# A change to a kernel

A Trainium2 kernel in raw Bass. Each change is traced through the code before it is run; then its result is given, and at the end why.

## The inputs

From the reference program:

~~~python
kernel_name = 'mk_vit_tower_d2_tok_img1024_r4_3e6fa6'
~~~

The reference program's inputs, by name, type and shape:

~~~text
x: float32 [16, 3, 112, 112]
L0_tok_W: float32 [256, 768]
L0_attn_Wq: float32 [256, 256]
L0_attn_Wk: float32 [256, 256]
L0_attn_Wv: float32 [256, 256]
L0_attn_Wb: float32 [256, 4]
L0_attn_conv_q: float32 [4, 256]
L0_attn_conv_k: float32 [4, 256]
L0_attn_conv_v: float32 [4, 256]
L0_attn_g_rms: float32 [64]
L0_attn_Wo: float32 [256, 256]
L0_attn_ln_g: float32 [256]
L0_attn_ln_b: float32 [256]
L0_ffn_wr: float32 [256, 8]
L0_ffn_br: float32 [8]
L0_ffn_w1: float32 [8, 256, 1024]
L0_ffn_b1: float32 [8, 1024]
L0_ffn_w2: float32 [8, 1024, 256]
L0_ffn_b2: float32 [8, 256]
L1_attn_norm_in_w: float32 [256]
L1_attn_conv_w: float32 [256, 1, 4]
L1_attn_conv_b: float32 [256]
L1_attn_q_w: float32 [256, 1024]
L1_attn_k_w: float32 [256, 1024]
L1_attn_v_w: float32 [256, 1024]
L1_attn_out_w: float32 [1024, 256]
L1_attn_alpha_w: float32 [256, 1024]
L1_attn_alpha_b: float32 [1024]
L1_attn_beta_w: float32 [256, 16]
L1_attn_beta_b: float32 [16]
L1_attn_head_norm_w: float32 [16, 64]
L1_attn_u1_w: float32 [256, 64]
L1_attn_u1_b: float32 [64]
L1_attn_u2_w: float32 [64, 256]
L1_attn_u2_b: float32 [256]
L1_attn_ff_norm_w: float32 [256]
L1_attn_ff_w1: float32 [256, 1024]
L1_attn_ff_w3: float32 [256, 1024]
L1_attn_ff_w2: float32 [1024, 256]
L1_ffn_w1: float32 [1024, 256]
L1_ffn_b1: float32 [1024]
L1_ffn_w2: float32 [256, 1024]
L1_ffn_b2: float32 [256]
~~~

## The kernel

This version passes the check below. Parts that the changes do not touch are left out, as marked.

~~~python
import concourse.bass as bass
from concourse import mybir
from contextlib import ExitStack
F32 = mybir.dt.float32
BF16 = mybir.dt.bfloat16
I32 = mybir.dt.int32
E4M3 = mybir.dt.float8e4
E5M10 = mybir.dt.float16
ALU = mybir.AluOpType
ACT = mybir.ActivationFunctionType
AX = mybir.AxisListType
P = 128
B, T, TP = 16, 49, 64
D, KT = 256, 2
BP, HB = B // 2, B // 2
HN = HB * T
# ... lines 17 to 19 left out
TAPS = 4
# ... lines 21 to 28 left out
for _name, _n in (("convq", 8), ("convk", 8), ("convv", 8), ("g_rms", 1), ("ln_g", 2), ("ln_b", 2),
                  ("norm_in", 2), ("conv_w", 8), ("conv_b", 2), ("alpha_b", 8), ("head_norm", 8),
# ... lines 31 to 35 left out
for _name, _n in (("mean", P), ("pick", 62), ("ident", P), ("tie", E), ("eps5", 1), ("eps6", 1), ("eps11", 1),
# ... lines 37 to 45 left out
def tower(nc, patches, tok_w, qkv0_w, wo0, small_w, moe_w1, moe_w2, moe_b1, moe_b2, rows, params, consts, masks,
          qka_w, v_w, out_w, u2_w, ff_w13, ff_w2, ffn_w1, ffn_w2, out):
    ctx = ExitStack()
    with ctx:
        def sb(name, cols, dt=F32):
            return ctx.enter_context(nc.sbuf_tensor(name, [P, cols], dt))
        def sem(name):
            return ctx.enter_context(nc.semaphore(name))
# ... lines 54 to 61 left out
        Y = sb("Y", KT * B * TP)[:, :].rearrange("p (k b t) -> p k b t", k=KT, b=B)
        work = sb("work", 4 * B * TP)
        WK = work[:, :].rearrange("p (s b t) -> p s b t", s=4, b=B)
        XC, SQ = WK[:, 0:2], WK[:, 2:4]
        sd = sb("sd", 2 * HN)[:, :].rearrange("p (n b t) -> p n b t", n=2, b=HB)
# ... lines 67 to 80 left out
        def at(off, n):
            assert off + n <= AR, (off, n)
            return arena[:, off:off + n]
        PS = ctx.enter_context(nc.psum_tensor("PS", [P, 8, 512], F32))
        def bank(i, p=slice(0, P)):
            return PS[p, i, 0:HN].rearrange("p (b t) -> p b t", b=HB)
        def c(name):
            return con[:, CON[name][0]:CON[name][0] + CON[name][1]]
        def mask(name):
            return msk[:, MASK[name][0]:MASK[name][0] + MASK[name][1]]
        def pcol(name, j=0, p=slice(0, P)):
            return par[p, PAR[name][0] + j:PAR[name][0] + j + 1]
        def half(x, n, t0=0):
            if len(x.shape) == 3:
                return x[:, HB * n:HB * n + HB, t0:t0 + T]
            return x[:, :, HB * n:HB * n + HB, t0:t0 + T]
        def over(x, k):
            return x.unsqueeze(1).broadcast_to([x.shape[0], k] + list(x.shape[1:]))
# ... lines 99 to 127 left out
        MW2 = [w[:, 2048:4096].rearrange("p (f n) -> p f n", f=FT) for w in MW]
        MB1 = [at(18592 + 8 * i, 8) for i in range(NW)]
        MB2 = [at(18592 + 8 * NW + D * i, D) for i in range(NW)]
        ZR = at(24608, NT * D)
        AP1 = at(0, H1 * BP * 2 * T).rearrange("p (h b c t) -> p h b c t", h=H1, b=BP, c=2)
        A1, PT1 = AP1[:, :, :, 0], AP1[:, :, :, 1]
        W1 = at(12544, BP * H1 * DH).rearrange("p (b n) -> p b n", b=BP)
        OT1 = at(0, FT * B * T).rearrange("p (k b t) -> p k b t", k=FT, b=B)
        S0 = 12544 + 8192
# ... lines 137 to 142 stand in the diff
        K_SET = [at(S0 + 4 * BT * i, BT).rearrange("p (b t) -> p b t", b=B) for i in range(NSET)]
        KQ_SET = [at(S0 + 4 * BT * i + BT, 2 * BT).rearrange("p (c b t) -> p c b t", c=2, b=B) for i in range(NSET)]
        FIRST_SET = [at(S0 + 4 * BT * i, 3 * BT).rearrange("p (x n) -> p x n", x=3)[:, 0:3:2] for i in range(NSET)]
        DECAY_SET = [at(S0 + 4 * BT * i + 3 * BT, BT).rearrange("p (b t) -> p b t", b=B) for i in range(NSET)]
        VW = work[:, 2 * big:4 * big].rearrange("p (k n) -> p k n", k=KT)
        OW = at(S0 + 8200 + 6272, FT * D).rearrange("p (f n) -> p f n", f=FT)
        GW = [at(S0 + 12800 + i * KT * 3 * P, KT * 3 * P).rearrange("p (k c n) -> p k c n", k=KT, c=3) for i in range(2)]
        FW13 = at(S0, KT * 2 * 1024).rearrange("p (k c n) -> p k c n", k=KT, c=2)
        FW2 = at(S0 + 4096, FT * D).rearrange("p (f n) -> p f n", f=FT)
# ... lines 152 to 160 left out
        loads = {n: sem("loaded_" + n) for n in (
            "patches0", "patches1", "patches2", "patches3", "patches4", "patches5", "consts", "qkv0", "wo0", "v1", "out_w", "ff13", "ff2", "ffn1", "ffn2")}
        w_loaded = [sem(f"expert_loaded{i}") for i in range(NW)]
        g_loaded = [sem(f"heads_loaded{i}") for i in range(2)]
        out_stored = sem("out_stored")
        zeroed = sem("zeroed")
        fill_ready = sem("fill_ready")
        def spin(n, i):
            for _ in range(n):
                nc.tensor.matmul(PS[:, i, 0:2 * P], fill[:, 0:P], fill, start=True, stop=True)
        def table_ahead(func):
            nc.scalar.activation(sd[:, 1, HB - 1, T - 1:T], fill[:, 0:1], func)
        class Norm:
            s = {n: sem("norm_" + n) for n in
# ... lines 175 to 177 left out
            twin_rooted, twin_inverted, twin_spread = [sem("twin_" + x) for x in ("rooted", "inverted", "spread")]
            count, centres = 0, 0
            def __init__(self, src, dst, eps, center=True, twin=False):
                self.twin, self.spread_bank = twin, 5 if twin else 2
# ... lines 182 to 185 left out
            def pe(self, pe, wait, spare, n_spin=16):
                spin(n_spin, spare)
                if self.center:
                    for n in range(2):
                        wait(pe, n)
                        for k in range(KT):
                            m = nc.tensor.matmul(bank(n), c("mean"), half(self.src[:, k], n),
                                                 start=(k == 0), stop=(k == KT - 1))
                        m.then_inc(self.s["mean_summed"], 1)
                if self.center:
                    spin(10, 7)
                for n in range(2):
                    pe.wait_ge(self.s["squared"], self.v + n + 1)
                    for k in range(KT):
                        for q in range(4):
                            b = HB * n + 2 * q
                            m = nc.tensor.matmul(
                                PS[32 * q:32 * q + 32, 2 + n, 0:2 * T].rearrange("p (b t) -> p b t", b=2),
                                c("mean")[:, 0:32], SQ[:, k, b:b + 2, 0:T], start=(k == 0), stop=(k == KT - 1))
                    m.then_inc(self.s["var_summed"], 1)
                spin(4, 7)
                if self.twin:
                    for n in range(2):
                        pe.wait_ge(self.twin_inverted, n + 1)
                        self.spread_out(n, self.twin_quarters[n]).then_inc(self.twin_spread, 1)
# ... lines 211 to 217 stand in the diff
                                         c("ident")[:, 32 * q:32 * q + 1].broadcast_to([P, P]), quarters,
                                         start=True, stop=True)
                return m
            def act(self, act, wait=None):
                for n in range(2):
                    if wait is not None:
                        wait(act, n)
                    if self.center:
                        act.wait_ge(self.s["centred"], self.vc + n + 1)
                    nc.scalar.activation(half(SQ, n), half(XC if self.center else self.src, n),
                                         ACT.Square).then_inc(self.s["squared"], 1)
                for n in range(2):
                    act.wait_ge(self.s["var_summed"], self.v + n + 1)
                    if self.twin:
                        nc.scalar.activation(self.twin_quarters[n],
                                             PS[:, 2 + n, 0:2 * T].rearrange("p (b t) -> p b t", b=2), ACT.Sqrt,
                                             bias=c("eps11"), scale=1.0 + 1e-6).then_inc(self.twin_rooted, 1)
                    nc.scalar.activation(self.quarters[n],
                                         PS[:, 2 + n, 0:2 * T].rearrange("p (b t) -> p b t", b=2), ACT.Sqrt,
                                         bias=c(self.eps)).then_inc(self.s["rooted"], 1)
            def dve_center(self, dve):
                if self.center:
                    for n in range(2):
                        dve.wait_ge(self.s["mean_summed"], self.vc + n + 1)
                        nc.vector.tensor_tensor(half(XC, n), half(self.src, n), over(bank(n), KT),
# ... lines 243 to 247 left out
            def spread(self, dve, n):
                dve.wait_ge(self.s["spread"], self.v + n + 1)
                return bank(self.spread_bank + n)
            def dve(self, dve):
                self.dve_center(dve)
                self.dve_invert(dve)
                for n in range(2):
                    nc.vector.tensor_tensor(half(self.dst, n), half(XC, n), over(self.spread(dve, n), KT),
                                            ALU.mult).then_inc(self.s["done"], 1)
        def conv(dve, dst, src, name, c0, bias, s, base):
            nc.vector.tensor_scalar(dst, src[:, :, 3:52], pcol(name, c0 + 3), bias, ALU.mult,
                                    *(() if bias is None else (ALU.add,))).then_inc(s, 1)
            for i, j in enumerate((2, 1, 0)):
                dve.wait_ge(s, base + i + 1)
                nc.vector.scalar_tensor_tensor(dst, src[:, :, j:j + T], pcol(name, c0 + j), dst,
                                               ALU.mult, ALU.add).then_inc(s, 1)
        class Delta:
            s = {n: sem("delta_" + n) for n in (
# ... lines 266 to 307 left out
            def pe_sums(self, pe, bank_):
                for m_ in range(4):
                    m = nc.tensor.transpose(PS[:, bank_, m_ * P:(m_ + 1) * P],
                                            ss[:, 2 * m_:2 * m_ + 2].rearrange("p b t -> p (b t)"), c("ident"))
                m.then_inc(self.s["sums_turned"], 1)
            def pe_cols(self, pe, bank_):
                self.wait(pe, "lengths", self.n_lengths)
                nc.tensor.transpose(PS[0:self.S, bank_, 0:P], beta_kk[:, 0:self.S], c("ident"))
                nc.tensor.transpose(PS[0:self.S, bank_, P:2 * P], beta_k[:, 0:self.S], c("ident")) \
                    .then_inc(self.s["cols_turned"], 1)
            def pe_rows(self, pe, g):
                if g >= 4:
                    self.wait(pe, "rows_in", g - 3)
                for r in range(4):
                    m = nc.tensor.transpose(PS[0:self.S, g % 4, r * P:(r + 1) * P],
                                            self.Am[:, :, 1 + 4 * g + r], c("ident"))
                m.then_inc(self.s["turned_in"], 1)
            def dve_lengths(self, dve):
# ... lines 326 to 330 left out
                steps += [
                    lambda: nc.vector.scalar_tensor_tensor(q_eps[:, 0:S], r[:, 0], self.eps, r[:, 0],
                                                           ALU.mult, ALU.mult),
                    lambda: nc.vector.reciprocal(inv_k[:, 0:S], r[:, 1]),
                    lambda: nc.vector.tensor_tensor(beta_k[:, 0:S], beta_tok[:, 0:S], inv_k[:, 0:S], ALU.mult),
                    lambda: nc.vector.tensor_tensor(beta_kk[:, 0:S], beta_k[:, 0:S], inv_k[:, 0:S], ALU.mult),
                    lambda: nc.vector.tensor_scalar(inv_k[:, 0:S], inv_k[:, 0:S], c("second"), None, ALU.mult)]
                for i, step in enumerate(steps):
# ... lines 339 to 347 left out
            def dve_solve(self, dve):
# ... lines 349 to 352 left out
                for g in range(self.NGI):
# ... lines 354 to 356 left out
                    nc.vector.tensor_tensor(
                        self.NS[:, t - BL * k:t - BL * k + 4, :, BL * k:BL * k + nj],
                        PS[0:S, g % 4, :].rearrange("p (r c i) -> p r c i", r=4, c=2)[:, :, :, BL * k:BL * k + nj],
                        bt[:, t:t + 4].broadcast_to([S, 4, 2, nj]), ALU.mult).then_inc(self.s["rows_in"], 1)
# ... lines 361 to 365 left out
                for i in range(BL - 1):
# ... lines 367 to 370 left out
                    nc.vector.tensor_tensor(
                        tmp, self.NS4[:, i + 1:BL, :, i:i + 1].broadcast_to([S, n, 4, i + 1]),
                        self.TS4[:, i:i + 1, :, 0:i + 1].broadcast_to([S, n, 4, i + 1]), ALU.mult) \
# ... lines 374 to 384 left out
            def pe_out(self, pe, ahead=None):
                S = self.S
                for g, (t0, t1) in enumerate(GROUPS):
# ... lines 388 to 392 left out
                    for k in range(2):
                        for r in range(t1 - t0):
                            m = nc.tensor.transpose(PS[:, 2 * (g % 2) + k, r * S:(r + 1) * S],
                                                    self.window(t0 + r, k), c("ident")[0:S, 0:S])
                    m.then_inc(self.s["turned_out"], 1)
            def act_roots(self, act, bank_):
                S = self.S
                self.wait(act, "sums_turned", 1)
                for i in range(2):
                    nc.scalar.activation(
                        root[:, i * S:(i + 1) * S].rearrange("p (h n m) -> p n m h", h=self.nh, n=2),
                        PS[:, bank_, :].rearrange("p (m k n h) -> p k n m h", m=4, k=2, n=2)[:, i, :, :, 0:self.nh],
                        ACT.Sqrt, bias=self.root_bias).then_inc(self.s["rooted"], 1)
# ... lines 406 to 409 left out
            def act_out(self, act, g):
# ... lines 411 to 413 left out
                for k, name in enumerate(("first", "second")):
# ... lines 415 to 426 left out
            def pe_apply(self, pe, between=None):
                n = self.nh // 2
                def turn(j):
                    self.wait(pe, "y_done", j + 1)
                    for q_ in range(2):
                        if j >= 2:
                            self.wait(pe, "y_kept", 2 * (j - 2) + q_ + 1)
                        for b in range(4):
                            m = nc.tensor.transpose(PS[:, 2 * (j % 2) + q_, b * P:(b + 1) * P],
                                                    self.W[:, 4 * q_ + b, j * P:(j + 1) * P], c("ident"))
# ... lines 437 to 486 left out
                def project(f):
                    self.wait(pe, "y_kept", 2 * (f + 1))
                    for u in (0, 2, 1, 3):
                        m = nc.tensor.matmul(bank(4 + u), self.OW[:, f, (u // 2) * P:(u // 2 + 1) * P],
                                             half(self.OT[:, f], u % 2), start=(f == 0), stop=(f == n - 1))
# ... lines 492 to 557 left out
            def dve_apply(self, dve):
                for i in range(1, self.nh + 9):
                    h = i - 1
                    if h < self.nh:
# ... lines 562 to 564 left out
                        nc.vector.tensor_tensor(
                            self.ZT[h % 2], PS[:, 2 + h % 2, :].rearrange("p (b v) -> p b v", b=BP),
                            inv_k[:, h * BP:(h + 1) * BP].unsqueeze(2).broadcast_to([P, BP, DH]),
                            ALU.mult).then_inc(self.s["z_kept"], 1)
# ... lines 569 to 574 left out
                    if 0 <= h < self.nh and h % 2:
# ... lines 576 to 581 left out
                        nc.vector.scalar_tensor_tensor(v, v, 1.0 / DH, self.sums(q_eps, g), ALU.mult, ALU.add) \
# ... lines 583 to 586 left out
            def dve_scale(self, dve, j):
# ... lines 588 to 592 left out
                nc.vector.tensor_tensor(y, y, self.sums(y_var, j).unsqueeze(3).broadcast_to([P, BP, 2, DH]),
                                        ALU.mult).then_inc(self.s["y_done"], 1)
        class WideDelta(Delta):
# ... lines 596 to 605 left out
            def block(self, cc, k):
                s_ = 2 * cc + k
                return slice(32 * s_, 32 * s_ + 32), slice(TP * cc, TP * cc + TP), \
                    c("ident")[TP * cc:TP * cc + TP, TP * cc + BL * k:TP * cc + BL * k + BL]
            def pool_clear(self, pool):
                nc.gpsimd.memset(TS0, 0.0).then_inc(self.s["unit"], 1)
            def pe_cols(self, pe, bank_):
                self.wait(pe, "lengths", self.n_lengths)
                for cc in range(2):
                    for k in range(2):
                        o, r, one_block = self.block(cc, k)
                        for i, x in enumerate((beta_kk, beta_k)):
# ... lines 618 to 634 left out
            def dve_solve(self, dve):
                self.wait(dve, "lengths", self.n_lengths + 1)
                nj = BL - 1
                for n, t in enumerate((slice(1, self.HALF), slice(self.HALF, BL))):
# ... lines 639 to 641 left out
                    nc.vector.tensor_tensor(
                        self.NSw[:, t, 0:nj],
                        PS[:, n, a:a + rows_ * BL].rearrange("p (t j) -> p t j", j=BL)[:, :, 0:nj],
                        self.cols[:, 0, t].unsqueeze(2).broadcast_to([P, rows_, nj]), ALU.mult) \
# ... lines 646 to 650 left out
                for i in range(BL - 1):
# ... lines 652 to 655 left out
                    nc.vector.tensor_tensor(
                        tmp, self.NSw[:, i + 1:BL, i:i + 1].broadcast_to([P, n, i + 1]),
                        self.TSw[:, i:i + 1, BL:BL + i + 1].broadcast_to([P, n, i + 1]), ALU.mult) \
# ... lines 659 to 662 left out
            def pe_out(self, pe):
                S = self.S
                for g, (t0, t1) in enumerate(GROUPS):
# ... lines 666 to 668 left out
                    for r in range(t1 - t0):
                        for cc in range(2):
                            for k in range(2):
                                t = t0 + r
                                if BL * k + t < T:
                                    o, q_, _ = self.block(cc, k)
                                    m = nc.tensor.matmul(PS[q_, 2 * (g % 2) + k, r * S:(r + 1) * S],
                                                         self.TSw[o, t, BL * (1 - k):BL * (1 - k) + TP],
                                                         c("ident")[o, o], start=True, stop=True)
                    m.then_inc(self.s["turned_out"], 1)
        tok_mm, tok_kept = sem("tok_mm"), sem("tok_kept")
        ln_a = Norm(H, X, "eps5")
        proj0, proj0_kept = sem("proj0"), sem("proj0_kept")
        beta0_mm, beta0_kept = sem("beta0_mm"), sem("beta0_kept")
        conv0, silu0 = sem("conv0"), sem("silu0")
        qk_sq, qk_sum, qk_done = [sem("qk0_" + x) for x in ("squared", "summed", "kept")]
        v0_turned, v0_kept = sem("v0_turned"), sem("v0_kept")
        pairs0_mm, pairs0_kept = sem("pairs0_mm"), sem("pairs0_kept")
        delta0 = WideDelta(None, H0, A0, PT0, W0, U0, D0, OT0, None, None, c("eps6"), None, 1e-5,
                       lambda j: pcol("g_rms"), WO0)
        wo_kept = sem("wo_kept")
        ln_b = Norm(Y, Y, "eps5")
        aff, res0 = sem("ln_affine"), sem("residual0")
        ln_c = Norm(H, X, "eps5")
        sc_mm, sc_step, ranks_mm, x_turned, x_kept, cleared, scattered = [sem("route_" + x) for x in (
            "scores", "step", "ranks", "turned", "x_kept", "cleared", "scattered")]
        gathered = [sem(f"answers_gathered{i}") for i in range(BP // 2)]
        stored = [sem(f"answers_stored{i}") for i in range(2)]
        xs_loaded = [sem(f"rows_loaded{i}") for i in range(NT)]
        xt_mm, xt_kept, up_mm, gelu, down_mm, y_kept, y_turned, moe_res = [
            sem("moe_" + x) for x in ("rows_turned", "rows_kept", "up", "gelu", "down", "kept",
# ... lines 700 to 705 stand in the diff
            sem("level_" + x) for x in ("mm", "kept", "kept_act", "moving", "keys", "ends")]
        delta1 = Delta(delta0, H1, A1, PT1, W1, U1, D1, OT1, NS1, TS1, 0.0, 1e-6, 1e-6,
                       lambda j: pcol("head_norm", j), OW)
        gate_mm, gate_act = sem("gate_mm"), sem("gate_act")
        ow_kept = sem("ow_kept")
        rms_ff = Norm(X, None, "eps6", center=False)
        rff = sem("rms_ff_out")
        ff_mm, ff_silu, ff_g, ff_down, ff_res = [sem("ff_" + x) for x in ("mm", "silu", "gated", "down", "res")]
        ln_e = Norm(H, X, "eps5")
        wq_kept, bq_step, l_mm, l_quant, l_down, l_kept, fin = [
            sem("ffn_" + x) for x in ("wq", "bq", "mm", "quantized", "down", "kept", "fin")]
# ... lines 717 to 745 left out
        def place_of(part):
            return {gk: i for i, gk in enumerate([gk for gk in order if part(*gk)])}
        kept_by_dve = place_of(lambda g, k: k <= 3)
        kept_by_act = place_of(lambda g, k: k >= 4)
        moving_of = {}
        for _g, _k in order:
            if _k == 0 or 1 <= _k <= 5:
                moving_of[_g, _k + (_k > 0)] = len(moving_of)
        keys_of = place_of(lambda g, k: k >= 2)
        ends_of = place_of(lambda g, k: 2 <= k <= 5)
        def pieces(x, tau):
            if x == 1 and tau < LAG:
# ... lines 758 to 764 stand in the diff
                    piece[_p] = len(piece)
        summed = {}
        for _g, _k in order:
            if _k == 0:
                summed[_g] = len(summed)
        def one(x):
            return x.rearrange("e p n -> (e p) n") if len(x.shape) == 3 else \
                x.rearrange("e p k n -> (e p) k n") if len(x.shape) == 4 else x
        def pick(g):
# ... lines 774 to 777 left out
        def rep_b(x):
            return x.unsqueeze(1).broadcast_to([P, BP, E])
# ... lines 780 to 785 left out
        route = [
            lambda: tt(sc[:, 0], PS[:, 4, 0:BP * E].rearrange("p (b e) -> p b e", b=BP), rep_b(br_rows), ALU.add),
            lambda: nc.vector.tensor_reduce(scm[:, 0], sc[:, 0], AX.X, ALU.max),
            lambda: tt(sc[:, 1], sc[:, 0], scm[:, 0].unsqueeze(2).broadcast_to([P, BP, E]), ALU.is_equal),
            lambda: tt(sc[:, 2], sc[:, 1], rep_b(c("tie")), ALU.mult),
            lambda: nc.vector.tensor_reduce(scm[:, 1], sc[:, 2], AX.X, ALU.max),
            lambda: tt(sc[:, 3], sc[:, 2], scm[:, 1].unsqueeze(2).broadcast_to([P, BP, E]), ALU.is_equal),
            lambda: ts(sc[:, 3], sc[:, 3], c("valid"), None, ALU.mult),
# ... lines 794 to 798 left out
        route += [
            lambda: tt(c7, sc[:, 5, BP - 1].unsqueeze(2).broadcast_to([P, E, 7]),
                       c("sizes").unsqueeze(1).broadcast_to([P, E, 7]), ALU.is_gt),
            lambda: nc.vector.tensor_reduce(n_tiles, c7, AX.X, ALU.add),
            lambda: nc.vector.tensor_tensor_scan(tiles_upto, c("ones")[:, 0:E], n_tiles, 0.0, ALU.mult, ALU.add),
            lambda: tt(base, tiles_upto, n_tiles, ALU.subtract),
            lambda: ts(base, base, float(P), None, ALU.mult),
            lambda: tt(sc[:, 4], sc[:, 4], sc[:, 5], ALU.add),
            lambda: tt(sc[:, 4], sc[:, 4], rep_b(base), ALU.add),
            lambda: tt(sc[:, 4], sc[:, 4], sc[:, 3], ALU.mult),
            lambda: nc.vector.tensor_reduce(scm[:, 5], sc[:, 4], AX.X, ALU.add),
            lambda: ts(scm[:, 5], scm[:, 5], 1.0, c("valid"), ALU.subtract, ALU.mult),
# ... lines 811 to 813 left out
            lambda: tt(c14, c("tiles").unsqueeze(2).broadcast_to([P, NT, E]),
                       tiles_upto.unsqueeze(1).broadcast_to([P, NT, E]), ALU.is_ge),
# ... lines 816 to 825 left out
        def _(sp):
# ... lines 827 to 863 left out
            for g in range(2, FT):
                sp.wait_ge(g_mm, piece[g - 2, 5] + 1)
# ... lines 866 to 874 left out
            for v in range(4):
                k, n = v // 2, v % 2
                sp.wait_ge(fin, v + 1)
                sp.dma_start(out[k * P:(k + 1) * P].rearrange("d b t -> d (b t)")[:, n * HN:(n + 1) * HN],
                             RES[:, k, HB * n:HB * n + HB].rearrange("p b t -> p (b t)")).then_inc(out_stored, 16)
            sp.wait_ge(out_stored, 64)
        @block.gpsimd
        def _(pool):
            nc.gpsimd.memset(ZR, 0.0).then_inc(zeroed, 1)
            for x in (CV, KQ, VF):
                nc.gpsimd.memset(x, 0.0).then_inc(zeroed, 1)
            for x in (X, Y, ss, A0, PT0):
                nc.gpsimd.memset(x, 0.0).then_inc(zeroed, 1)
            pool.wait_ge(proj0, 12)
            pool.wait_ge(cleared, 16)
# ... lines 890 to 895 stand in the diff
                pool.wait_ge(x_kept, b + 1)
                pool.indirect_dma_start(by_expert, bass.IndirectOffsetOnAxis(scatter_row[:, b:b + 1], 0),
                                        XTOK[:, b], None).then_inc(scattered, 16)
            for i in range(2):
                pool.wait_ge(stored[i], 16 * NT // 2)
            for b in range(BP):
                pool.indirect_dma_start(YG[:, b], None, answers,
                                        bass.IndirectOffsetOnAxis(gather_row[:, b:b + 1], 0)) \
                    .then_inc(gathered[b // 2], 16)
            pool.wait_ge(moe_res, BP)
            nc.gpsimd.memset(at(0, H1 * BP * 2 * T), 0.0).then_inc(zeroed, 1)
            def older_keys(g, k):
# ... lines 908 to 916 left out
                if h == 32:
                    nc.gpsimd.tensor_tensor(K[:, :, 0:1], K[:, :, 0:1], ends[:, :, 16:17], ALU.mult).then_inc(lv_keys, 1)
                    return
                n = 2 if h == 16 else 48 // h
                kb, eb = blocks(K, q)[:, :, 0:n], blocks(ends, q)
                older, end = kb[:, :, :, 0], eb[:, :, 0:n, 1, q - 1:q]
                if q == 1:
                    older, end = older[:, :, :, 0], end[:, :, :, 0]
                else:
                    end = end.broadcast_to([P, B, n, q])
                nc.gpsimd.tensor_tensor(older, older, end, ALU.mult).then_inc(lv_keys, 1)
# ... lines 928 to 934 stand in the diff
                        g, k = at_step(x, tau)
                        if 1 <= k <= 5:
                            older_keys(g, k + 1)
                if tau == TURNED:
                    pool.wait_ge(lv_mm, unit[FT - NSET + 1, 6] + 1)
                    delta1.pool_clear(pool)
            delta1.pool_apply(pool)
        @block.scalar
        def _(act):
# ... lines 944 to 946 left out
            for i, u in enumerate((0, 2, 1, 3)):
                act.wait_ge(tok_mm, i + 1)
                nc.scalar.activation(half(H[:, u // 2], u % 2), bank(u), ACT.Copy).then_inc(tok_kept, 1)
            ln_a.act(act)
            act.wait_ge(zeroed, 2)
            for u in range(12):
                act.wait_ge(proj0, u + 1)
                nc.scalar.activation(CV[:, u // 2, HB * (u % 2):HB * (u % 2) + HB, 3:52], bank(4 + u % 4),
# ... lines 955 to 960 left out
            for j in range(6):
                act.wait_ge(conv0, 4 * (j + 1))
                x = dst0[j][:, :, 0:T]
                nc.scalar.activation(x, x, ACT.Silu).then_inc(silu0, 1)
# ... lines 965 to 976 left out
                nc.scalar.activation(XTOK[:, b], PS[:, b % 4, 0:D], ACT.Copy).then_inc(x_kept, 1)
            for j in range(NT):
                act.wait_ge(w_loaded[j % NW], 64 * (j // NW + 1))
                if j >= 2:
                    act.wait_ge(down_mm, j - 1)
                for f in range(FT):
                    if f % 4 == 0:
                        act.wait_ge(up_mm, 2 * j + f // 4 + 1)
                    nc.scalar.activation(G[:, j % 2, f], PS[:, 4 + 2 * (j % 2) + f // 4, (f % 4) * P:(f % 4 + 1) * P],
# ... lines 986 to 994 stand in the diff
                act.wait_ge(v1_mm, u + 1)
                nc.scalar.activation(W1[:, b, n * 512:(n + 1) * 512], PS[:, value_bank(u), :], ACT.Copy).then_inc(v1_kept, 1)
            def keep_piece(g, u):
                cc, n = u // 2, u % 2
                dst = (KQ_SET[g % NSET][:, 1], K_SET[g % NSET], DECAY_SET[g % NSET])[cc]
                src = bank(piece[g, u] % 3)
                if u == 0:
                    if g >= NSET:
                        act.wait_ge(lv_mm, unit[g - NSET, 6] + 1)
                    if g >= 2:
                        act.wait_ge(g_sum, summed[g - 2] + 1)
                act.wait_ge(g_mm, piece[g, u] + 1)
                if cc < 2:
                    nc.scalar.activation(half(dst, n), src, ACT.Copy).then_inc(g_copied, 1)
                    nc.scalar.activation(half(WK[:, 2 * (g % 2) + cc], n), src, ACT.Square).then_inc(g_kept, 1)
                else:
                    nc.scalar.activation(half(dst, n), src, ACT.Sigmoid, bias=pcol("alpha_b", g)).then_inc(g_kept, 1)
            def keep_level(g, k):
# ... lines 1013 to 1015 left out
                dst = AP1[:, 2 * g:2 * g + 2].rearrange("p h b c t -> p h (b c) t")
                for cc in range(2):
                    o = TP * cc
                    if k == 4:
                        for n in range(3):
                            m = nc.scalar.activation(dst[o:o + 9 + 16 * n, :, :, 9 + 16 * n:17 + 16 * n],
                                                     src[o:o + 9 + 16 * n, :, :, 8 * n:8 * n + 8], ACT.Copy)
                    elif k == 6:
                        m = nc.scalar.activation(dst[o:o + 17, :, :, 17:T], src[o:o + 17], ACT.Copy)
                    else:
# ... lines 1026 to 1032 stand in the diff
                    if at_step(x, tau) is not None:
                        g, k = at_step(x, tau)
                        if k >= 5:
                            act.wait_ge(lv_act, kept_by_act[g, k - 1] + 1)
                        if k >= 4:
                            keep_level(g, k)
                    for g, u in pieces(x, tau):
                        keep_piece(g, u)
                if tau == TURNED:
# ... lines 1042 to 1044 left out
                if tau == TURNED + 1:
                    for n in range(2):
                        act.wait_ge(gate_mm, n + 1)
                        nc.scalar.activation(sd[0:DH, n], bank(1 + n, slice(0, DH)), ACT.Silu,
                                             bias=pcol("u1_b", 0, slice(0, DH))).then_inc(gate_act, 1)
                if 0 <= tau - TURNED - 1 < V_TAIL:
                    keep_value(tau - TURNED - 1)
            def keep_gate(u):
                act.wait_ge(gate_mm, 3 + u)
                nc.scalar.activation(half(Y[:, u // 2], u % 2), bank(4 + u), ACT.Sigmoid,
                                     bias=pcol("u2_b", u // 2)).then_inc(gate_act, 1)
# ... lines 1056 to 1072 left out
            for f in range(FT):
                for n in range(2):
# ... lines 1075 to 1077 left out
                    nc.scalar.activation(G1[:, f % 3, n * HN:(n + 1) * HN], PS[:, 4 + 2 * n, 0:HN], ACT.Silu) \
# ... lines 1079 to 1081 left out
            for f in range(FT):
# ... lines 1083 to 1085 left out
                nc.scalar.activation(HQ[:, f % 4].rearrange("p (n x) -> p n x", n=2),
                                     PS[:, 4 + 2 * (f % 2):6 + 2 * (f % 2), 0:HN], ACT.Relu,
                                     bias=pcol("ffn_b1", f), saturate=False).then_inc(l_quant, 1)
            act.wait_ge(bq_step, 2)
            for v in range(4):
                k, n = v // 2, v % 2
                act.wait_ge(l_down, FT + v)
                nc.scalar.activation(YQ[:, k, HB * n:HB * n + HB], bank(v), ACT.Identity,
                                     bias=pcol("ffn_b2", k)).then_inc(l_kept, 1)
        @block.tensor
        def _(pe):
            pe.wait_ge(fill_ready, 2)
            spin(16, 7)
# ... lines 1099 to 1108 left out
            for u in range(12):
# ... lines 1110 to 1113 left out
                for k in range(KT):
                    m = nc.tensor.matmul(bank(4 + u % 4), QW[:, k, j * P:(j + 1) * P], half(X[:, k], n),
# ... lines 1116 to 1126 left out
            for g in range(2):
                for cc in range(2):
                    for n in range(2):
                        m = nc.tensor.matmul(bank(4, lengths_rows(cc, n)), pick(g), half(WK[:, 2 * cc + g], n),
# ... lines 1131 to 1134 left out
            for b in range(BP):
                if b >= 4:
                    pe.wait_ge(v0_kept, b - 3)
                for k in range(KT):
                    m = nc.tensor.transpose(PS[:, b % 4, k * P:(k + 1) * P],
                                            VF[:, k, 2 * b:2 * b + 2].rearrange("p b t -> p (b t)"), c("ident"))
# ... lines 1141 to 1174 left out
            for b in range(BP):
                if b >= 4:
                    pe.wait_ge(x_kept, b - 3)
                for k in range(KT):
                    m = nc.tensor.transpose(PS[:, b % 4, k * P:(k + 1) * P],
                                            X[:, k, 2 * b:2 * b + 2].rearrange("p b t -> p (b t)"), c("ident"))
                m.then_inc(x_turned, 1)
            pe.wait_ge(sc_step, 7)
            for i, name in enumerate(("upto_rows", "ones")):
# ... lines 1184 to 1187 left out
            def turn(j):
# ... lines 1189 to 1191 left out
                for k in range(KT):
                    m = nc.tensor.transpose(PS[:, j % 2, k * P:(k + 1) * P], XS[:, j, k * P:(k + 1) * P], c("ident"))
# ... lines 1194 to 1214 left out
            spin(60, 7)
# ... lines 1216 to 1221 left out
                if j:
                    down(j - 1)
            down(NT - 1)
            for b in range(BP):
                if b % 2 == 0:
                    pe.wait_ge(gathered[b // 2], 32)
                if b >= 4:
                    pe.wait_ge(moe_res, b - 3)
                for k in range(KT):
# ... lines 1231 to 1238 stand in the diff
                if i >= 3:
                    pe.wait_ge(g_kept, i - 2)
                for k in range(KT):
                    m = nc.tensor.matmul(bank(i % 3), GW[g % 2][:, k, u // 2], half(Y[:, k], u % 2),
                                         start=(k == 0), stop=(k == KT - 1))
                m.then_inc(g_mm, 1)
            def lengths(g):
                pe.wait_ge(g_kept, piece[g, 3] + 1)
                for cc in range(2):
                    for n in range(2):
                        m = nc.tensor.matmul(bank(3, lengths_rows(cc, n)), pick(g), half(WK[:, 2 * (g % 2) + cc], n),
                                             start=(summed[g] == 0), stop=(summed[g] == FT - 1))
                m.then_inc(g_sum, 1)
            def small(g, k):
                K, moving = K_SET[g % NSET], KQ_SET[g % NSET]
                pb = 4 + 2 * (g % 2)
                if k == 0:
                    pe.wait_ge(g_kept, piece[g, 3] + 1)
# ... lines 1257 to 1267 left out
                for pair in range(BP):
                    for hd in range(2):
                        r = slice(DH * hd, DH * hd + DH)
                        for b in (2 * pair, 2 * pair + 1):
                            o = PS[TP * (b % 2):TP * (b % 2) + T, pb + hd]
                            if k == 0:
                                v, o = moving[r, 1, b], o[:, pair * T:(pair + 1) * T]
                            else:
                                v = later(moving[r, :, b], LEVELS[k - 1])
                                o = o[:, pair * 64:pair * 64 + 64].rearrange("p (c s) -> p c s", c=2)
# ... lines 1278 to 1284 stand in the diff
                if u >= V_TAIL + 4:
                    pe.wait_ge(v1_kept, u - 3)
                for k in range(KT):
                    m = nc.tensor.matmul(PS[:, value_bank(u), :], Y[:, k, 2 * b:2 * b + 2].rearrange("p b t -> p (b t)"),
                                         VW[:, k, n * 512:(n + 1) * 512], start=(k == 0), stop=(k == KT - 1))
                m.then_inc(v1_mm, 1)
            for tau in range(N_STEPS):
                for x in range(2):
                    if at_step(x, tau) is not None:
# ... lines 1294 to 1299 left out
                    if tau >= 7 * (FT // 2 - 1) + LAG:
                        pe.wait_ge(g_kept, len(piece))
                if tau == TURNED - 1:
                    for b in range(BP):
                        for k in range(KT):
                            m = nc.tensor.matmul(PS[:, 0, b * H1:(b + 1) * H1],
                                                 Y[:, k, 2 * b:2 * b + 2].rearrange("p b t -> p (b t)"), wb1[:, k],
                                                 start=(k == 0), stop=(k == KT - 1))
                    m.then_inc(b1_mm, 1)
                if tau == TURNED:
                    pe.wait_ge(Norm.s["done"], ln_d.vc + 2)
                    for n in range(2):
                        for k in range(KT):
                            m = nc.tensor.matmul(bank(1 + n, slice(0, DH)), u1[:, k], half(X[:, k], n),
# ... lines 1314 to 1336 left out
            def gate(u):
                nc.tensor.matmul(bank(4 + u), u2[0:DH, (u // 2) * P:(u // 2 + 1) * P], sd[0:DH, u % 2],
# ... lines 1339 to 1360 left out
            def ff_up(f):
                for n in range(2):
                    if f:
                        pe.wait_ge(ff_g, 2 * (f - 1) + n + 1)
                    for cc in range(2):
                        for k in range(KT):
                            m = nc.tensor.matmul(bank(4 + 2 * n + cc), FW13[:, k, cc, f * P:(f + 1) * P],
                                                 half(SQ[:, k], n), start=(k == 0), stop=(k == KT - 1))
# ... lines 1369 to 1387 left out
            def l_up(f):
                if f >= 2:
                    pe.wait_ge(l_quant, f - 1)
                for n in range(2):
                    for k in range(KT):
                        m = nc.tensor.matmul(bank(4 + 2 * (f % 2) + n), LW1[:, k, f * P:(f + 1) * P],
                                             half(X[:, k], n), start=(k == 0), stop=(k == KT - 1))
# ... lines 1395 to 1409 left out
        def _(dve):
# ... lines 1411 to 1417 left out
            for j in range(6):
                dve.wait_ge(proj0_kept, 2 * (j + 1))
                conv(dve, dst0[j][:, :, 0:T], CV[:, j], taps[j // 2], TAPS * (j % 2), None, conv0, 4 * j)
            dve.wait_ge(qk_sum, 1)
            nc.vector.tensor_copy(ss[:, 0:HB, 0:T], bank(4)).then_inc(qk_done, 1)
# ... lines 1423 to 1425 left out
            for u in range(4):
# ... lines 1427 to 1429 left out
                for cc, (dst, name) in enumerate(((A0, "strict"), (PT0, "upto"))):
                    m = mask(name).unsqueeze(1).unsqueeze(1).broadcast_to([P, 2, 4, T])
# ... lines 1432 to 1437 left out
            for i, u in enumerate((0, 2, 1, 3)):
                delta0.wait(dve, "proj_mm", i + 1)
                nc.vector.tensor_tensor(half(Y[:, u // 2], u % 2), bank(4 + u), half(X[:, u // 2], u % 2), ALU.add) \
                    .then_inc(wo_kept, 1)
            ln_b.dve(dve)
            for n in range(2):
                for k in range(KT):
                    y = half(Y[:, k], n)
                    dve.wait_ge(Norm.s["done"], ln_b.vc + n + 1)
                    nc.vector.tensor_scalar(y, y, pcol("ln_g", k), pcol("ln_b", k), ALU.mult, ALU.add).then_inc(aff, 1)
                dve.wait_ge(aff, 2 * (n + 1))
                nc.vector.tensor_tensor(half(H, n), half(H, n), half(Y, n), ALU.add).then_inc(res0, 1)
            ln_c.dve(dve)
            dve.wait_ge(sc_mm, 1)
            for i, step in enumerate(route):
# ... lines 1453 to 1466 left out
            for b in range(BP):
                dve.wait_ge(y_turned, b + 1)
                h = H[:, :, 2 * b:2 * b + 2, 0:T]
                nc.vector.tensor_tensor(
                    h, h, PS[:, 4 + b % 4, 0:D].rearrange("p (k c t) -> p k c t", k=KT, c=2)[:, :, :, 0:T],
                    ALU.add).then_inc(moe_res, 1)
            nc.vector.memset(XP1[:, :, :, 0:3], 0.0).then_inc(cvw, 1)
            ln_d.dve_center(dve)
            for n in range(2):
# ... lines 1476 to 1489 stand in the diff
            dve.wait_ge(zeroed, 10)
            def keep_diagonal(g):
                pb = 4 + 2 * (g % 2)
                dve.wait_ge(lv_mm, unit[g, 0] + 1)
                src = PS[:, pb:pb + 2, 0:HN].rearrange("p h (b t) -> p h b t", b=BP)
                mk = mask("diag").unsqueeze(1).unsqueeze(1).broadcast_to([P, 2, BP, T])
                nc.vector.copy_predicated(PT1[:, 2 * g:2 * g + 2], mk, src).then_inc(lv_kept, 1)
            def keep_level(g, k):
                pb, h = 4 + 2 * (g % 2), LEVELS[k - 1]
# ... lines 1499 to 1504 left out
            def first_moving(g):
                dve.wait_ge(g_kept, piece[g, 5] + 1)
                nc.vector.tensor_tensor(KQ_SET[g % NSET].rearrange("p c b t -> p c (b t)"), FIRST_SET[g % NSET],
                                        over(DECAY_SET[g % NSET].rearrange("p b t -> p (b t)"), 2), ALU.mult) \
                    .then_inc(lv_moving, 1)
            def later_moving(g, k):
# ... lines 1511 to 1516 left out
                if h == 32:
                    v = moving[:, :, :, 33:T]
                    nc.vector.tensor_tensor(v, v, over(ends[:, :, 32:33].broadcast_to([P, B, 16]), 2),
                                            ALU.mult).then_inc(lv_moving, 1)
                elif h == 2:
                    v = moving[:, :, :, 2:T:2]
                    nc.vector.tensor_tensor(v, v, over(ends[:, :, 1:T:2], 2), ALU.mult).then_inc(lv_moving, 1)
                else:
                    end = blocks(ends, q)[:, :, :, 0, q - 1:q].broadcast_to([P, B, 48 // h, q])
                    for cc in range(2):
                        v = blocks(moving[:, cc], q)[:, :, :, 1]
                        m = nc.vector.tensor_tensor(v, v, end, ALU.mult)
                    m.then_inc(lv_moving, 1)
            for tau in range(N_STEPS):
# ... lines 1531 to 1541 left out
                if tau == TURNED - 1:
                    dve.wait_ge(g_sum, FT)
                    nc.vector.tensor_copy(ss[:, 0:HB, 0:T], bank(3)).then_inc(ss_kept, 1)
                if tau == TURNED:
                    dve.wait_ge(b1_mm, 1)
                    nc.vector.tensor_tensor(beta_tok[:, :].rearrange("p (h b) -> p h b", h=H1),
                                            PS[:, 0, 0:P].rearrange("p (b h) -> p h b", h=H1),
                                            bb_rows.unsqueeze(2).broadcast_to([P, H1, BP]), ALU.add).then_inc(b1_added, 1)
# ... lines 1550 to 1556 left out
            for i, u in enumerate((0, 2, 1, 3)):
                k, n = u // 2, u % 2
                delta1.wait(dve, "proj_mm", i + 1)
                nc.vector.tensor_tensor(half(Y[:, k], n), half(Y[:, k], n), bank(4 + u), ALU.mult).then_inc(ow_kept, 1)
                dve.wait_ge(ow_kept, 2 * i + 1)
                nc.vector.tensor_tensor(half(X[:, k], n), half(X[:, k], n), half(Y[:, k], n), ALU.add) \
                    .then_inc(ow_kept, 1)
            rms_ff.dve_invert(dve)
            for n in range(2):
                scale = rms_ff.spread(dve, n)
                for k in range(KT):
                    nc.vector.scalar_tensor_tensor(half(SQ[:, k], n), half(X[:, k], n), pcol("ff_norm", k),
                                                   scale, ALU.mult, ALU.mult).then_inc(rff, 1)
            for f in range(FT):
                for n in range(2):
                    dve.wait_ge(ff_silu, 2 * f + n + 1)
                    g_ = G1[:, f % 3, n * HN:(n + 1) * HN]
                    nc.vector.tensor_tensor(g_, g_, PS[:, 5 + 2 * n, 0:HN], ALU.mult).then_inc(ff_g, 1)
                if f == 1:
                    for n in range(2):
                        dve.wait_ge(ow_kept, 4 * (n + 1))
                        nc.vector.tensor_tensor(half(H, n), half(H, n), half(X, n), ALU.add).then_inc(ff_res, 1)
# ... lines 1579 to 1585 left out
            for n in range(2):
                dve.wait_ge(ff_down, FT + n)
                dve.wait_ge(ff_res, n + 1)
                nc.vector.tensor_tensor(half(H, n), half(H, n),
                                        PS[:, 2 * n:2 * n + 2, 0:HN].rearrange("p k (b t) -> p k b t", b=HB), ALU.add) \
                    .then_inc(ff_res, 1)
            ln_e.dve(dve)
            for v in range(4):
                k, n = v // 2, v % 2
                b = slice(HB * n, HB * n + HB)
                dve.wait_ge(l_kept, v + 1)
                nc.vector.tensor_tensor(RES[:, k, b], half(H[:, k], n), YQ[:, k, b], ALU.add).then_inc(fin, 1)
# ... lines 1598 to 1603 left out
def _constants(np):
# ... lines 1605 to 1610 left out
    put("ident", np.eye(P))
# ... lines 1612 to 1625 left out
    def mput(name, f, toks):
        for i in range(T):
            for s, t in enumerate(toks):
# ... lines 1629 to 1636 left out
def kernel(**inputs):
# ... lines 1638 to 1644 left out
    conv = lambda w: w.T.reshape(KT, P, TAPS).transpose(1, 0, 2).reshape(P, KT * TAPS)
    params = np.concatenate([
        conv(a["L0_attn_conv_q"]), conv(a["L0_attn_conv_k"]), conv(a["L0_attn_conv_v"]),
        np.concatenate([a["L0_attn_g_rms"]] * 2)[:, None], _cols(np, a["L0_attn_ln_g"]),
        _cols(np, a["L0_attn_ln_b"]), _cols(np, a["L1_attn_norm_in_w"]),
        conv(a["L1_attn_conv_w"].reshape(D, TAPS).T), _cols(np, a["L1_attn_conv_b"]),
# ... lines 1651 to 1661 left out
    arrays = {
# ... lines 1663 to 1668 left out
        "moe_b2": np.broadcast_to(a["L0_ffn_b2"][:, None], (E, P, D)),
# ... lines 1670 to 1686 left out
~~~

## The check

Each version is built for the chip and then run in the instruction-level simulator with its race detector on. The run must end, and the outputs must be finite and agree with the reference within bounds. A version can fail by a data race, a semaphore race, a deadlock, NaN or inf, wrong values, a read of memory that it has not written, or a refusal by the build. The simulator fills memory that was never written with NaN and refuses most reads of bytes that still belong to an earlier tile.

## Change 1, to the kernel above

~~~diff
--- before.py
+++ after.py
@@ -137,6 +137,7 @@
         NS1, TS1 = at(S0, BL * 4 * BL), at(S0 + 2500, BL * ROW)
         U1 = at(S0 + 8200, H1 * BP * T).rearrange("p (h b t) -> p h b t", h=H1, b=BP)
         D1 = at(S0, H1 * BP * DH).rearrange("p (h b v) -> p h b v", h=H1, b=BP)
+        TAP1 = at(32868, TAPS * P).rearrange("p (j n) -> p j n", j=TAPS)
         XP1 = at(S0, KT * B * 52).rearrange("p (k b t) -> p k b t", k=KT, b=B)
         big = B * TP
         NSET, BT = 4, B * T
@@ -211,7 +212,8 @@
                 for n in range(2):
                     pe.wait_ge(self.s["inverted"], self.v + n + 1)
                     self.spread_out(self.spread_bank + n, self.quarters[n]).then_inc(self.s["spread"], 1)
-                spin(6, 7)
+                if not self.twin:
+                    spin(6, 7)
             def spread_out(self, i, quarters):
                 for q in range(4):
                     m = nc.tensor.matmul(PS[:, i, 2 * T * q:2 * T * (q + 1)].rearrange("p (b t) -> p b t", b=2),
@@ -700,6 +702,7 @@
                                       "turned", "res")]
         ln_d = Norm(H, X, "eps5", twin=True)
         cvw, conv1, silu1 = sem("conv1_in"), sem("conv1"), sem("silu1")
+        taps_ready, conv1_mm = sem("taps_ready"), sem("conv1_mm")
         b1_mm, b1_added, b1_kept, v1_mm, v1_kept = sem("beta1_mm"), sem("beta1_added"), sem("beta1_kept"), sem("v1_mm"), sem("v1_kept")
         g_mm, g_copied, g_kept, g_sum, ss_kept = [sem("g_" + x) for x in ("mm", "copied", "kept", "summed", "sums_kept")]
         lv_mm, lv_kept, lv_act, lv_moving, lv_keys, lv_ends = [
@@ -758,7 +761,8 @@
                 return [(1, 2 * tau), (1, 2 * tau + 1)]
             gk = at_step(x, tau)
             return [(gk[0] + 2, gk[1] - 1)] if gk is not None and gk[1] and gk[0] + 2 < FT else []
-        piece = {(0, _u): _u for _u in range(6)}
+        FIRST = (0, 2, 4, 1, 3, 5)
+        piece = {(0, _u): _i for _i, _u in enumerate(FIRST)}
         for _tau in range(N_STEPS):
             for _x in range(2):
                 for _p in pieces(_x, _tau):
@@ -890,6 +894,9 @@
             pool.wait_ge(qk_sum, 1)
             delta0.pool_clear(pool)
             delta0.pool_apply(pool)
+            for j in range(TAPS):
+                nc.gpsimd.tensor_tensor(TAP1[:, j], c("ident"), pcol("conv_w", TAPS + j).broadcast_to([P, P]),
+                                        ALU.mult).then_inc(taps_ready, 1)
             pool.wait_ge(sc_step, N_ROUTE)
             pool.wait_ge(cleared, 16)
             for b in range(BP):
@@ -928,7 +935,7 @@
                 pool.wait_ge(lv_keys, keys_of[g, k] + 1)
                 e0, e1 = eb[:, :, :, 0, q - 1], eb[:, :, :, 1, q - 1]
                 nc.gpsimd.tensor_tensor(e1, e1, e0, ALU.mult).then_inc(lv_ends, 1)
-            pool.wait_ge(silu1, 2)
+            pool.wait_ge(silu1, 4)
             for tau in range(N_STEPS):
                 for x in range(2):
                     if at_step(x, tau) is not None:
@@ -986,9 +993,11 @@
                                          ACT.Gelu, bias=MB1[j % NW][:, f:f + 1]).then_inc(gelu, 1)
             table_ahead(ACT.Sqrt)
             ln_d.act(act)
-            for k in range(KT):
-                act.wait_ge(conv1, 4 * (k + 1))
-                nc.scalar.activation(Y[:, k, :, 0:T], Y[:, k, :, 0:T], ACT.Silu).then_inc(silu1, 1)
+            for n in range(2):
+                act.wait_ge(conv1_mm, n + 1)
+                nc.scalar.activation(half(Y[:, 1], n), bank(4 + 3 * n), ACT.Silu, bias=pcol("conv_b", 1)).then_inc(silu1, 1)
+                act.wait_ge(conv1, TAPS * (n + 1))
+                nc.scalar.activation(half(Y[:, 0], n), half(Y[:, 0], n), ACT.Silu).then_inc(silu1, 1)
             act.wait_ge(Norm.s["done"], ln_d.vc + 2)
             def keep_value(u):
                 b, n = u // 2, u % 2
@@ -1026,7 +1035,7 @@
                         nc.scalar.activation(dst[o:o + 1, :, :, 1:17], src[o:o + 1, :, :, 0:16], ACT.Copy)
                         m = nc.scalar.activation(dst[o:o + 33, :, :, 33:T], src[o:o + 33, :, :, 16:32], ACT.Copy)
                 m.then_inc(lv_act, 1)
-            for u in range(6):
+            for u in FIRST:
                 keep_piece(0, u)
             for tau in range(N_STEPS):
                 for x in range(2):
@@ -1231,8 +1240,13 @@
                     m = nc.tensor.transpose(PS[:, 4 + b % 4, k * P:(k + 1) * P], YG[:, b, k * P:(k + 1) * P], c("ident"))
                 m.then_inc(y_turned, 1)
             ln_d.pe(pe, wait_half(moe_res, BP // 2, BP), 0, 0)
-            spin(40, 7)
-            pe.wait_ge(silu1, 2)
+            pe.wait_ge(taps_ready, TAPS)
+            for n in range(2):
+                pe.wait_ge(cvw, (2, 4)[n])
+                for j in range(TAPS):
+                    m = nc.tensor.matmul(bank(4 + 3 * n), TAP1[:, j], XP1[:, 1, HB * n:HB * n + HB, j:j + T],
+                                         start=(j == 0), stop=(j == TAPS - 1))
+                m.then_inc(conv1_mm, 1)
             def project(g, u):
                 i = piece[g, u]
                 pe.wait_ge(g_loaded[g % 2], 16 * (g // 2 + 1))
@@ -1278,7 +1292,8 @@
                                 o = o[:, :, 0:slots_of(LEVELS[k - 1])].rearrange("p c (n i) -> p c n i", n=v.shape[2])
                             m = nc.tensor.matmul(o, K[r, b, :], v, start=True, stop=True)
                 m.then_inc(lv_mm, 1)
-            for u in range(6):
+            for u in FIRST:
+                pe.wait_ge(silu1, 2 + 2 * (u % 2))
                 project(0, u)
             def value(u):
                 b, n = u // 2, u % 2
@@ -1476,14 +1491,19 @@
                 dve.wait_ge(Norm.twin_rooted, n + 1)
                 nc.vector.reciprocal(ln_d.twin_quarters[n], ln_d.twin_quarters[n]).then_inc(Norm.twin_inverted, 1)
             ln_d.dve_invert(dve)
-            for n in range(2):
+            def conv1_in(n, k):
                 dve.wait_ge(Norm.twin_spread, n + 1)
-                for k in range(KT):
-                    nc.vector.scalar_tensor_tensor(XP1[:, k, HB * n:HB * n + HB, 3:52], half(XC[:, k], n),
-                                                   pcol("norm_in", k), bank(n), ALU.mult, ALU.mult).then_inc(cvw, 1)
-            dve.wait_ge(cvw, 5)
-            for k in range(KT):
-                conv(dve, Y[:, k, :, 0:T], XP1[:, k], "conv_w", TAPS * k, pcol("conv_b", k), conv1, 4 * k)
+                nc.vector.scalar_tensor_tensor(XP1[:, k, HB * n:HB * n + HB, 3:52], half(XC[:, k], n),
+                                               pcol("norm_in", k), bank(n), ALU.mult, ALU.mult).then_inc(cvw, 1)
+            def conv1_first(n):
+                dve.wait_ge(cvw, 3 + 2 * n)
+                conv(dve, half(Y[:, 0], n), XP1[:, 0, HB * n:HB * n + HB], "conv_w", 0, pcol("conv_b", 0), conv1, TAPS * n)
+            conv1_in(0, 1)
+            conv1_in(0, 0)
+            conv1_in(1, 1)
+            conv1_first(0)
+            conv1_in(1, 0)
+            conv1_first(1)
             for n in range(2):
                 nc.vector.tensor_tensor(half(X, n), half(XC, n), over(ln_d.spread(dve, n), KT),
                                         ALU.mult).then_inc(Norm.s["done"], 1)
~~~

### Trace

1. The diff, hunk by hunk.
 - TAP1: arena columns 32868 to 33380, four [P, 128] matrices.
 - Norm.pe: the last `spin(6, 7)` is skipped when twin (PE, bank 7).
 - New semaphores `taps_ready` and `conv1_mm`.
 - `FIRST = (0, 2, 4, 1, 3, 5)`: piece numbers of head group 0 are permuted.
 - Pool: four `tensor_tensor` writes into TAP1.
 - Pool: wait on `silu1` goes from 2 to 4.
 - ACT: per half n, Silu from bank 4 + 3n into Y[:,1], then Silu in place on Y[:,0]; four `silu1` increments.
 - ACT: `keep_piece(0, u)` in FIRST order.
 - PE: `spin(40, 7)` and the `silu1` wait go; eight diagonal matmuls into banks 4 and 7.
 - PE: `project(0, u)` in FIRST order, waiting `silu1` at 2 or 4.
 - DVE: XP1 fill and conv are split into `conv1_in(n, k)` and `conv1_first(n)`.

2. TAP1 placement. S0 = 12544 + 8192 = 20736 and BT = 784. Set 3 starts at 20736 + 9408 = 30144, so DECAY_SET[3] spans 32496 to 33280, which overlaps TAP1. GW[0] starts at 33536, beyond 33380. Does DECAY_SET[3] get written while PE still reads TAP1? ACT writes it in `keep_piece`, after its waits on `conv1_mm` 1 and 2, and those increments follow the matmuls that read TAP1. That is ordered. U1, 28936 to 35208, also covers TAP1 but belongs to delta1, later. Against earlier tenants (delta0's arrays, XTOK, YG, the expert buffers), the deciding offsets are left out, as is AR; ZR starts at 24608 and NT is not printed. Nothing can be decided there.

3. TAP1 contents and legality. `TAP1[:, j] = ident * conv_w[:, 4 + j]`, SBUF only, so Pool is legal. `c("ident")` and `par` are loaded before Pool's `proj0` 12 wait could be met as far as the constants feeding PE go; the params load itself is in left-out lines. PE waits `taps_ready` 4 before the first matmul. The product `TAP1[:, j].T @ XP1[:, 1, ..., j:j+T]` gives conv_w[:, 4+j] * x shifted by j, the same as `conv` with c0 = 4, where tap 3 uses 3:52 and tap j uses j:j+T. Output is 8*49 = 392 fp32 columns, within one bank; start at j = 0, stop at j = 3. The bias enters in the ACT Silu. Values agree.

4. Banks 4 and 7. Earlier: answer transposes in 4 + b % 4, read by DVE with `moe_res`; `ln_d.pe` waits `moe_res` up to BP before. Twin spread goes to banks 0 and 1, the ordinary spread to 5 and 6, so neither collides with 4 or 7. PE spins on bank 7 precede in PE order, and MATMULs complete in program order by the Trainium skill's TensorE page. After the conv matmul into bank 7, does another spin touch it while ACT reads? The twin spin was in Norm.pe, earlier anyway, and `spin(40, 7)` is gone. Level matmuls use banks 4 to 7 only after all `project(0, u)`, that is after `silu1` 4. Closed.

5. `cvw` counts. The memset makes 1; `conv1_in(0,1)` 2; `conv1_in(0,0)` 3; `conv1_in(1,1)` 4; `conv1_in(1,0)` 5. PE waits 2 for n = 0 and 4 for n = 1: exactly the k = 1 halves it reads, memset included. `conv1_first(0)` waits 3, `conv1_first(1)` waits 5. Only DVE increments, a strict FIFO engine. Right.

6. `conv1` and `silu1`. `conv1_first(0)` takes `conv1` to 4, with inner waits at 1, 2, 3; the second uses base 4 to reach 8. ACT waits 4 and 8. `silu1` becomes 1 and 2 for half 0, 3 and 4 for half 1. No cycle: ACT's order is conv1_mm 1, conv1 4, conv1_mm 2, conv1 8, and none of those waits on PE's projections. DVE's later normalisation waits only `spread`, given earlier by PE. No deadlock shows.

7. Permuted pieces. piece[0,3] = 4, so `lengths` and `small` wait `g_kept` 5, covering u = 0, 2, 4, 1, 3, which includes the four Square pieces. piece[0,5] = 5, so `first_moving` waits 6. ACT keeps in the same order and u = 0 is still first. `project` with i >= 3 waits `g_kept` i - 2, matching bank reuse i % 3. Consistent.

8. Banks 0 to 2 at the first projections. `project` writes `bank(i % 3)`. Trips: u = 0, i = 0, bank 0, wait `silu1` 2; u = 2, i = 1, bank 1, wait `silu1` 2; u = 4, i = 2, bank 2, wait 2; u = 1, i = 3, bank 0, wait 4. Who last reads banks 0 and 1? DVE's `conv1_in(n, k)` reads `bank(n)`, the twin spread. For bank 0 both reads, `conv1_in(0,1)` and `conv1_in(0,0)`, precede `conv1_first(0)`, whose end gives `conv1` 4, then `silu1` 2, then PE. Ordered.

9. Is bank 1 equally protected? Its readers are `conv1_in(1,1)` and `conv1_in(1,0)`. The first gives `cvw` 4, which PE waits on. The second stands after `conv1_first(0)` in the DVE stream:
 `conv1_first(0)` / `conv1_in(1, 0)` / `conv1_first(1)`.
 PE's write at i = 1 needs `silu1` 2, which needs `conv1` 4, the last increment of `conv1_first(0)`, an instruction before `conv1_in(1,0)`. The only signals after that read are `cvw` 5, awaited by DVE alone in the printed lines, and `conv1` 8, which leads to `silu1` 3's successor, 4. PE waits for `silu1` 4 first at u = 1, i = 3, after it has already written bank 1.

10. Could another wait cover it? `project` waits `g_loaded[0]` 16, a weight load issued from left-out SP lines; nothing printed ties that to `cvw` 5. The `g_kept` wait applies only from i = 3. ACT's waits before `silu1` 2 are `conv1_mm` 1 and `conv1` 4. Before the change, PE waited `silu1` 2 with both convs done, so all four reads were behind it. Now a DVE read of PS[:, 1, 0:392] and a PE write of PS[:, 1, 0:392] are unordered. The Trainium skill's PSUM page asks for a semaphore guard by bank × quadrant and says that the hardware does not arbitrate. In practice DVE likely reads first, since ACT's Silu and PE's bank 0 pieces come between, but timing is not an ordering.

11. The remaining places. Bank 2 at i = 2 last held variance, read by ACT's Sqrt before its Silu instructions. `keep_piece` writes WK[:, 0:2], which is XC, and K_SET[0] over XP1, but ACT waits `Norm.s["done"]` `ln_d.vc + 2` first, after all DVE reads; PE's XP1 reads are behind `conv1_mm` 2. Pool's `silu1` 4 is right for starting after the full Y.

12. Forecast. Numbers, counts and legality hold. The one fault found is the unordered access to bank 1 between `conv1_in(1, 0)` and `project(0, 2)`, present on every schedule as a missing edge, which a race detector would report. Doubt remains only over the unseen SP wait and the arena offsets.

Verdict before the run: it fails with a data race (chance of passing: 14 in 100).

### Result

The version failed with a data race.

~~~text
PsumBankConflict: PSUM bank conflict (core 0): PE WRITE(PS) and the earlier DVE READ(PS) both use PSUM bank 1, partitions 0-31, and nothing orders them: the earlier instruction is DVE instruction #228 and engine PE is only synchronized with DVE instructions through #227.
Prior Instruction I-7910 : DVE TensorScalarPtr wait:S[twin_spread]>=2 out=[dt.float32@arena_set+21155:[[37256, 128], [52, 8], [1, 49]]] in=[dt.float32@work_set+512:[[4096, 128], [64, 8], [1, 49]], dt.float32@par_set+29:[[72, 128], [1, 1]], dt.float32@PS_set+512:[[4096, 128], [1, 392]]] op0=AluOpType.mult reverse0=False op1=AluOpType.mult reverse1=False apply_transpose=False is_tensor_scalar_addr=False is_scalar_tensor_tensor=True is_tensor_tensor_scan=False negate_second_output=False  update:S[conv1_in]++1
Current Instruction I-3448 :  PE Matmult wait:S[heads_loaded0]>=16 out=[dt.float32@PS_set+512:[[4096, 128], [1, 392]]] in=[dt.float32@Y_set:[[2048, 128], [64, 8], [1, 49]], dt.float32@arena_set+33664:[[37256, 128], [1, 128]]] start_tensor_calc=True stop_tensor_calc=False tile_size=(128, 128) tile_position=(0, 0) 
~~~

## Trying a fix

Steps 9 and 10 found it. DVE #228 writes arena 21155 = 20736 + 416 + 3, so it is `conv1_in(1, 0)` reading bank 1; I-3448 reads arena 33664 = 33536 + 128 and Y from offset 0, that is half 0, so it is `project(0, 2)`. PE's `silu1` wait reaches only #227, the last instruction of `conv1_first(0)`.

~~~diff
--- before.py
+++ after.py
@@ -1295,4 +1295,6 @@
             for u in FIRST:
                 pe.wait_ge(silu1, 2 + 2 * (u % 2))
+                if u == 2:
+                    pe.wait_ge(cvw, 5)
                 project(0, u)
             def value(u):
~~~

`cvw` reaches 5 only when `conv1_in(1, 0)` completes, so both DVE reads of bank 1 stand before PE's first write there. That read waits only for `twin_spread` 2, which PE gave earlier, so no cycle arises; 5 is the last printed increment. Bank 0 stays behind `silu1` 2 and later pieces follow in PE order. The remaining risk is a hidden fault around left-out SP waits or TAP1's earlier tenants. Chance of passing: 85 in 100.

The patched version passed the check.

The pass confirms that `cvw` 5 gives the missing order; the patched version was not run on a chip. The patch cures the fault and gives up only the overlap of `conv1_in(1, 0)` with `project(0, 2)` and, behind it in PE order, `project(0, 4)`. In the forecast, "PE's first write there" is false: PE already wrote the means and the twin spread to bank 1, and this is only the first write there by `project`. Moving `conv1_in(1, 0)` before `conv1_first(0)` would also order the read by the printed lines; it was not run.

## Why change 1 failed

The rule is that an engine may overwrite a PSUM bank × quadrant that another engine reads only when the write is ordered after the last read. It comes from the Trainium skill's PSUM page: guard by bank × quadrant, since hardware does not arbitrate. In the starting kernel `pe.wait_ge(silu1, 2)` followed both convolutions. On a chip nothing holds the write back; an overlap would raise `PSUM_COLLISION` and could spoil the read. Whether the timings overlap there is not run.

The trace in hindsight. The trace's forecast was right, by the true cause; steps 9 and 10 decided it. Step 9 is false in "The only signals after that read are `cvw` 5": `conv1` 5 to 7 and two `Norm.s["done"]` increments follow too. The finding stands, because ACT's wait on `done` reaches PE first through `g_kept`, awaited from i = 3, and PE's own printed wait on `done`, at `TURNED`, comes later still. Step 2 on older arena tenants, step 3 on the parameter load and step 11 on Pool's need for `silu1` 4 rested on left-out lines. Step 10's "DVE likely reads first" is, for the chip, a guess that no run shows. The message settles that the weight wait adds no order. The patched version's pass settles, for the simulator, the TAP1 placement and the counts.

To carry over. When a wait covering a whole stage is split into per-half waits and the producer's work is interleaved, list every reader of each PSUM bank and check that the next writer's wait is counted after the last one, not merely after the half whose data it consumes.
